# A change to a kernel

A Trainium2 kernel in raw Bass. Each change is traced through the code before it is run; then its result is given, and at the end why.

## The kernel

This version passes the check below. Parts that the changes do not touch are left out, as marked.

~~~python
import numpy as np
import concourse.bass as bass
from concourse import mybir
from contextlib import ExitStack
F32 = mybir.dt.float32
I32 = mybir.dt.int32
ALU = mybir.AluOpType
ACT = mybir.ActivationFunctionType
AX_X = mybir.AxisListType.X
P = 128
D = 64
WT = 4
G = 8
R = WT + G
CR = P * G
GH = G // 2
M8 = D + 1
PAD = 640
ZR = 32
JOIN = 4
L2_EPS = 1e-12
LN_EPS = 1e-5
SLOPE = 0.2
RSQRT_SEED = 0x5F3759DF
def wait(eng, sem, n):
    if n > 0:
        eng.wait_ge(sem, n)
def lies(count, i, ring):
    return len(range(i, count, ring))
def gnn_kernel(nc, x, src, dst, edge_weight, w1a, w2a, b1a, b2a, w1p, b1p, w2p, b2p, w1u, b1u, w2u, b2u, out):
    N = x.shape[0]
    E = src.shape[0]
    EC = E // P
    ER = E - EC * P
    NWIN = -(-E // (WT * P))
    TILES = NWIN * WT
    assert EC < TILES
    NCH = -(-N // CR)
    TAIL = N - (NCH - 1) * CR
    TG = next(g for g in range(G, 0, -1) if TAIL % g == 0 and TAIL // g <= P)
    TP = TAIL // TG
    STEPS = max(NWIN, NCH)
    EARLY = 28 * WT
    BEFORE_SCATTER = 3
    SPAN = ((1, 2, 3, 4), tuple(b % JOIN + 1 for b in range(WT)))
    JW = sum(SPAN[1])
    table = nc.dram_tensor("table", (3 * N + PAD, D), F32, kind="Internal").ap()
    state = nc.dram_tensor("state", (2 * N + PAD, D), F32, kind="Internal").ap()
    joins = nc.dram_tensor("joins", (NWIN, JW, P, P), F32, kind="Internal").ap()
    table_rows = table[0:3 * N, :].rearrange("(n a) f -> n (a f)", a=3)
    state_rows = state[0:2 * N, :].rearrange("(n a) f -> n a f", a=2)
    def chunk(rows, c):
        at = c * CR
        p, g = (TP, TG) if c == NCH - 1 else (P, G)
        return rows[at:at + p * g], p, g
    def clearing():
        at = 0
        while at < N:
            left = min(N - at, P * ZR)
            p = next(p for p in range(P, 0, -1) if left % p == 0 and left // p <= ZR)
            yield at, p, left // p
            at += left
    ctx = ExitStack()
    with ctx:
        def sb(name, shape, dt=F32, c=ctx):
            return c.enter_context(nc.sbuf_tensor(name, shape, dt))
        def pb(name, c, banks=1):
            return c.enter_context(nc.psum_tensor(name, [P, 512] if banks == 1 else [P, banks, 512], F32))
        def sem(name, c=ctx):
            return c.enter_context(nc.semaphore(name))
        node = [sb("node_src", [P, TILES], I32), sb("node_dst", [P, TILES], I32)]
        ew = sb("ew", [P, TILES])
        key = [sb(f"key{n}", [P, TILES]) for n in range(2)]
        sidx = [sb(f"sidx{n}", [P, TILES], I32) for n in range(2)]
        ident = sb("ident", [P, P])
        wz = sb("wz", [P, P])
        bz = sb("bz", [P, 1])
        bz2 = sb("bz2", [P, 1])
        cenz = sb("cenz", [P, M8])
        cen = sb("cen", [P, 2 * M8])
        wp1 = sb("wp1", [P, P])
        bp1 = sb("bp1", [P, 1])
        wp2 = sb("wp2", [P, P])
        bp2 = sb("bp2", [1, WT * D])
        ones = sb("ones", [1, P])
        wu1 = sb("wu1", [P, D])
        bu1 = sb("bu1", [P, 1])
        wu2 = sb("wu2", [P, P])
        bu2 = sb("bu2", [P, 1])
        weight_loads = []
        for t, w in ((wp1, w1p), (wp2, w2p), (wu2, w2u)):
            weight_loads += [(t[0:D, 0:D], w), (t[D:2 * D, D:2 * D], w)]
        weight_loads += [(wz[0:D, 0:D], w2a), (wz[D:2 * D, D:2 * D], w1a), (wu1[:, :], w1u)]
        for t, b in ((bp1, b1p), (bu1, b1u), (bu2, b2u)):
            for h in range(2):
                weight_loads.append((t[h * D:(h + 1) * D, 0:1], b.rearrange("(f o) -> f o", o=1)))
        weight_loads += [(bz[0:D, 0:1], b2a.rearrange("o f -> f o")), (bz[D:2 * D, 0:1], b1a.rearrange("o f -> f o"))]
        for g in range(WT):
            weight_loads.append((bp2[0:1, g * D:(g + 1) * D], b2p.rearrange("(o f) -> o f", o=1)))
        def first_edges():
            c = ExitStack()
            with c:
                XR, TR, MR = 4, 4, 3
                xg = sb("xg", [P, TILES, D], F32, c)
                xin = [sb(f"xin{s}", [P, G, D], F32, c) for s in range(XR)]
                rows2 = [sb(f"rows2_{s}", [P, G, 2, D], F32, c) for s in range(TR)]
                means = [sb(f"means{s}", [P, G], F32, c) for s in range(2)]
                zeros = sb("zeros", [P, ZR, D], F32, c)
                trash_i = sb("trash_i", [P, WT], I32, c)
                trash = [sb(f"trash{n}", [P, WT], F32, c) for n in range(2)]
                shift = [sb(f"shift{n}", [P, TILES], F32, c) for n in range(2)]
                before = [sb(f"before{n}", [P, TILES], F32, c) for n in range(2)]
                earlier = sb("earlier", [P, WT * P], F32, c)
                weigh = [[sb(f"weigh{n}_{s}", [P, sum(SPAN[n]) * P], F32, c) for s in range(2)] for n in range(2)]
                seen = [sb(f"seen{b}", [P, (b + 1) * P], F32, c) for b in range(WT)]
                ms = [sb(f"ms0_{s}", [P, WT, D], F32, c) for s in range(MR)]
                rowp = [[pb(f"rowp{n}_{s}", c) for s in range(2)] for n in range(2)]
                sums = [pb(f"sums0_{s}", c) for s in range(2)]
                prepared, masks, loaded, loaded2, keyed, padded, shifted = (sem(q) for q in (
                    "prepared", "masks", "loaded", "loaded2", "keyed", "padded", "shifted"))
                weights_in, zeroed, zeroed3 = sem("weights_in"), sem("zeroed"), sem("zeroed3")
                x_in = [sem(f"x_in{s}") for s in range(XR)]
                built = [sem(f"built{s}") for s in range(TR)]
                meaned, centred, copied = sem("meaned"), sem("centred"), sem("copied_x")
                joined = [sem(f"joined{s}") for s in range(2)]
                rows_up, weighed, counted = sem("rows_up0"), sem("weighed0"), sem("counted0")
                gated, indexed, indexed1 = sem("gated0"), sem("indexed0"), sem("indexed1")
                COARSE = EARLY // WT // 4 * 4
                RING = 12
                def arrival(k):
                    if k < COARSE:
                        return k // 4, 16 * WT * 4
                    pair = (k - COARSE) // 2
                    of = min(2, NWIN - COARSE - 2 * pair)
                    return COARSE // 4 + pair % RING, 16 * WT * (2 * (pair // RING) + of)
                gathered = [sem(f"gathered0_{q}") for q in range(COARSE // 4 + RING)]
                summed, taken, scattered = sem("summed0"), sem("taken0"), sem("scattered0")
                assert NWIN >= NCH
                order = [(0, 0)]
                done = 0
                for k in range(1, NWIN):
                    order.append((0, k))
                    while done < NWIN and (done <= k - 2 if k < BEFORE_SCATTER + 2 else done * NWIN <= k * (NWIN + 1)):
                        order.append((1, done))
                        done += 1
                order += [(1, w) for w in range(done, NWIN)]
                turn = {nk: q for q, nk in enumerate(order)}
                def block_of(n, k, b):
                    at = sum(SPAN[n][0:b])
                    return weigh[n][k % 2][:, at * P:(at + SPAN[n][b]) * P]
                with nc.Block() as block:
                    @block.sync
                    def _(sp):
                        def load_x(c):
                            of, p, g = chunk(x, c)
                            wait(sp, centred, c - XR + 1)
                            wait(sp, copied, c - XR + 1)
                            sp.dma_start(xin[c % XR][0:p, 0:g, :], of.rearrange("(g p) f -> p g f", g=g)).then_inc(x_in[c % XR], 16)
                        def store_rows(c):
                            to, p, g = chunk(table_rows[:, D:3 * D], c)
                            sp.wait_ge(centred, c + 1)
                            sp.wait_ge(copied, c + 1)
                            sp.dma_start(to.rearrange("(g p) f -> p g f", g=g),
                                         rows2[c % TR][0:p, 0:g, :, :].rearrange("p g a f -> p g (a f)")).then_inc(built[c % TR], 16)
                        def clear(rows, at, p, g, done):
                            sp.dma_start(rows[at:at + p * g, :].rearrange("(p g) f -> p g f", g=g), zeros[0:p, 0:g, :]).then_inc(done, 16)
                        sp.wait_ge(prepared, 1)
                        sp.dma_start(node[0][:, 0:EC], src[0:EC * P].rearrange("(p t) -> p t", p=P)).then_inc(loaded, 16)
                        if ER:
                            sp.dma_start(node[0][0:ER, EC:EC + 1], src[EC * P:E].rearrange("(p t) -> p t", t=1)).then_inc(loaded, 16)
                        for t, s in ((node[1], dst), (ew, edge_weight)):
                            sp.dma_start(t[:, 0:EC], s[0:EC * P].rearrange("(p t) -> p t", p=P)).then_inc(loaded2, 16)
                            if ER:
                                sp.dma_start(t[0:ER, EC:EC + 1], s[EC * P:E].rearrange("(p t) -> p t", t=1)).then_inc(loaded2, 16)
                        sp.wait_ge(prepared, 2)
                        pad = zeros[:, 0:PAD // P, :].rearrange("p r f -> p (r f)")
                        sp.dma_start(table[3 * N:3 * N + PAD, :].rearrange("(p r) f -> p (r f)", p=P), pad).then_inc(zeroed3, 16)
                        for c0 in range(XR):
                            load_x(c0)
                        for piece in clearing():
                            clear(table_rows[:, 0:D], *piece, zeroed3)
                        sp.dma_start(state[2 * N:2 * N + PAD, :].rearrange("(p r) f -> p (r f)", p=P), pad).then_inc(zeroed, 16)
                        sp.wait_ge(prepared, 3)
                        for to, of in weight_loads:
                            sp.dma_start(to, of).then_inc(weights_in, 16)
                        later = list(clearing())
                        for c0 in range(NCH):
                            store_rows(c0)
                            if c0 + XR < NCH:
                                load_x(c0 + XR)
                            if c0 % 3 == 2 and c0 // 3 < len(later):
                                clear(state_rows[:, 1, :], *later[c0 // 3], zeroed)
                        for piece in later[(NCH - 3) // 3 + 1:]:
                            clear(state_rows[:, 1, :], *piece, zeroed)
                        for s in range(TR):
                            sp.wait_ge(built[s], 16 * lies(NCH, s, TR))
                        sp.wait_ge(zeroed, 16 * (1 + len(later)))
                        sp.wait_ge(weights_in, 16 * len(weight_loads))
                    @block.gpsimd
                    def _(pool):
                        def gather(i):
                            pool.indirect_dma_start(out=xg[:, i, :], out_offset=None, in_=x[:, :],
                                                    in_offset=bass.IndirectOffsetOnAxis(ap=node[0][:, i:i + 1], axis=0),
                                                    ).then_inc(gathered[arrival(i // WT)[0]], 16)
                        def upto(k):
                            return min(EARLY + (TILES - EARLY) * k // (NWIN - 4), TILES)
                        def scatter(k):
                            pool.wait_ge(taken, k + 1)
                            pool.wait_ge(indexed, k + 1)
                            wait(pool, scattered, 16 * WT * k)
                            for b in range(WT):
                                i = k * WT + b
                                pool.indirect_dma_start(out=table[:, :], out_offset=bass.IndirectOffsetOnAxis(ap=sidx[0][:, i:i + 1], axis=0),
                                                        in_=ms[k % MR][:, b, :], in_offset=None, compute_op=ALU.add,
                                                        ).then_inc(scattered, 16)
                        pool.memset(ident[:, :], 0.0).then_inc(masks, 1)
                        pool.memset(earlier[:, :], 1.0).then_inc(masks, 1)
                        pool.wait_ge(masks, 2)
                        pool.affine_select(out=ident[:, :], in_=ident[:, :], compare_op=ALU.not_equal, fill=1.0, base=0,
                                           pattern=[[-1, P]], channel_multiplier=1).then_inc(masks, 1)
                        pool.affine_select(out=earlier[:, (WT - 1) * P:WT * P], in_=earlier[:, (WT - 1) * P:WT * P],
                                           compare_op=ALU.is_gt, fill=0.0, base=0, pattern=[[-1, P]], channel_multiplier=1
                                           ).then_inc(masks, 1)
                        pool.iota(trash_i[:, :], pattern=[[P, WT]], base=0, channel_multiplier=1).then_inc(masks, 1)
                        pool.wait_ge(loaded, 16 * (1 + (ER > 0)))
                        for i in range(EARLY):
                            gather(i)
                        pool.wait_ge(zeroed3, 16 * (1 + len(list(clearing()))))
                        for k in range(NWIN):
                            scatter(k)
                            for i in range(upto(k), upto(k + 1)):
                                gather(i)
                        pool.wait_ge(scattered, 16 * TILES)
                    @block.tensor
                    def _(pe):
                        def spread_rows(n, k):
                            q = turn[n, k]
                            if k >= 2:
                                pe.wait_ge(counted, turn[n, k - 2] + 1)
                            for b in range(WT):
                                i = k * WT + b
                                last = pe.transpose(rowp[n][k % 2][:, b * P:(b + 1) * P], key[n][:, i:i + 1].to_broadcast([P, P]),
                                                    ident[:, :])
                            last.then_inc(rows_up, 1)
                        def join(k):
                            pe.wait_ge(weighed, turn[0, k] + 1)
                            q, landed = arrival(k)
                            pe.wait_ge(gathered[q], landed)
                            wait(pe, taken, k - 1)
                            for a in range(WT):
                                for b in range(a, WT):
                                    last = pe.matmul(sums[k % 2][:, a * D:(a + 1) * D], block_of(0, k, b)[:, a * P:(a + 1) * P],
                                                     xg[:, k * WT + b, :], start=b == a, stop=b == WT - 1)
                            last.then_inc(summed, 1)
                        pe.wait_ge(masks, 5)
                        pe.wait_ge(padded, 2)
                        for n, k in order:
                            spread_rows(n, k)
                            if n == 0 and k >= 1:
                                join(k - 1)
                        join(NWIN - 1)
                    @block.scalar
                    def _(act):
                        def copy_x(c0):
                            act.wait_ge(x_in[c0 % XR], 16 * (c0 // XR + 1))
                            wait(act, built[c0 % TR], 16 * (c0 // TR))
                            act.activation(rows2[c0 % TR][:, :, 0, :], xin[c0 % XR][:, :, :], ACT.Copy).then_inc(copied, 1)
                        def take(k):
                            act.wait_ge(summed, k + 1)
                            wait(act, scattered, 16 * WT * (k - MR + 1))
                            act.activation(ms[k % MR][:, :, :].rearrange("p a f -> p (a f)"), sums[k % 2][:, 0:WT * D],
                                           ACT.Copy).then_inc(taken, 1)
                        def store_join(w):
                            act.wait_ge(weighed, turn[1, w] + 1)
                            act.dma_start(joins[w].rearrange("b p f -> p b f"), weigh[1][w % 2][:, :].rearrange("p (b f) -> p b f", f=P)
                                          ).then_inc(joined[w % 2], 16)
                        for n, k in order:
                            if n == 1:
                                store_join(k)
                                continue
                            if k >= 1:
                                take(k - 1)
                            if k < NCH:
                                copy_x(k)
                        take(NWIN - 1)
                        for s in range(2):
                            act.wait_ge(joined[s], 16 * lies(NWIN, s, 2))
                    @block.vector
                    def _(dve):
                        def build(c0):
                            s = c0 % TR
                            dve.wait_ge(x_in[c0 % XR], 16 * (c0 // XR + 1))
                            wait(dve, centred, c0 - 1)
                            dve.tensor_reduce(means[c0 % 2][:, :], xin[c0 % XR][:, :, :], AX_X, ALU.add).then_inc(meaned, 1)
                            wait(dve, built[s], 16 * (c0 // TR))
                            dve.wait_ge(meaned, c0 + 1)
                            dve.scalar_tensor_tensor(
                                out=rows2[s][:, :, 1, :], in0=means[c0 % 2][:, :].rearrange("p (g o) -> p g o", o=1).to_broadcast([P, G, D]),
                                scalar=-1.0 / D, in1=xin[c0 % XR][:, :, :], op0=ALU.mult, op1=ALU.add).then_inc(centred, 1)
                        def equal_rows(n, k):
                            q = turn[n, k]
                            dve.wait_ge(rows_up, q + 1)
                            if n == 0:
                                wait(dve, summed, k - 1)
                            else:
                                wait(dve, joined[k % 2], 16 * (k // 2))
                            for b in range(WT):
                                i, m = k * WT + b, SPAN[n][b]
                                last = dve.tensor_scalar(block_of(n, k, b), rowp[n][k % 2][:, (b + 1 - m) * P:(b + 1) * P],
                                                         key[n][:, i:i + 1], ew[:, i:i + 1], ALU.is_equal, ALU.mult)
                            last.then_inc(weighed, 1)
                            wait(dve, counted, q)
                            for b in range(WT):
                                i, m = k * WT + b, SPAN[n][b]
                                last = dve.scalar_tensor_tensor(
                                    out=seen[b][:, 0:m * P], in0=rowp[n][k % 2][:, (b + 1 - m) * P:(b + 1) * P],
                                    scalar=key[n][:, i:i + 1], in1=earlier[:, (WT - m) * P:WT * P], op0=ALU.is_equal, op1=ALU.mult,
                                    accum_out=before[n][:, i:i + 1])
                            last.then_inc(counted, 1)
                        def scatter_rows(k):
                            at = slice(k * WT, (k + 1) * WT)
                            dve.wait_ge(counted, turn[0, k] + 1)
                            dve.scalar_tensor_tensor(out=shift[0][:, at], in0=before[0][:, at], scalar=0.0, in1=shift[0][:, at],
                                                     op0=ALU.is_equal, op1=ALU.mult).then_inc(gated, 1)
                            dve.wait_ge(gated, k + 1)
                            dve.tensor_tensor(sidx[0][:, at], shift[0][:, at], trash[0][:, :], ALU.add).then_inc(indexed, 1)
                        def per_tile(t):
                            return t[:, :].rearrange("p (k b) -> p k b", b=WT)
                        for t in node:
                            dve.memset(t[:, EC:TILES], 0)
                        dve.memset(ew[:, EC:TILES], 0.0).then_inc(prepared, 1)
                        dve.memset(zeros[:, :, :], 0.0).then_inc(prepared, 1)
                        for t in (wp1, wp2, wu2, wz):
                            dve.memset(t[:, :], 0.0)
                        dve.memset(ones[:, :], 1.0)
                        dve.memset(cen[:, :], 0.0).then_inc(prepared, 1)
                        dve.memset(key[0][:, EC:TILES], 3.0 * N)
                        dve.memset(key[1][:, EC:TILES], 2.0 * N + 1).then_inc(keyed, 1)
                        dve.wait_ge(masks, 5)
                        dve.tensor_scalar(trash[0][:, :], trash_i[:, :], 3.0 * N + 1, None, ALU.add)
                        dve.tensor_scalar(trash[1][:, :], trash_i[:, :], 2.0 * N + 2, None, ALU.add).then_inc(keyed, 1)
                        dve.wait_ge(prepared, 3)
                        for h in range(2):
                            r, c0 = slice(h * D, (h + 1) * D), h * M8
                            dve.tensor_scalar(cen[r, c0:c0 + D], ident[r, h * D:(h + 1) * D], 1.0 / D, None, ALU.subtract)
                            dve.memset(cen[r, c0 + D:c0 + M8], D ** -0.5)
                            dve.tensor_scalar(cenz[r, 0:D], ident[r, h * D:(h + 1) * D], 1.0 / D, None, ALU.subtract)
                            dve.memset(cenz[r, D:M8], D ** -0.5)
                        dve.wait_ge(loaded, 16 * (1 + (ER > 0)))
                        dve.wait_ge(loaded2, 32 * (1 + (ER > 0)))
                        dve.wait_ge(keyed, 2)
                        for n, scale, first in ((0, 3.0, 0.0), (1, 2.0, 1.0)):
                            last = dve.tensor_scalar(key[n][:, 0:EC], node[1 - n][:, 0:EC], scale, first, ALU.mult, ALU.add)
                            if ER:
                                last = dve.tensor_scalar(key[n][0:ER, EC:EC + 1], node[1 - n][0:ER, EC:EC + 1], scale, first, ALU.mult, ALU.add)
                            last.then_inc(padded, 1)
                        dve.wait_ge(padded, 2)
                        for n in range(2):
                            dve.tensor_tensor(per_tile(shift[n]), per_tile(key[n]),
                                              trash[n][:, :].rearrange("p (o b) -> p o b", o=1).to_broadcast([P, NWIN, WT]),
                                              ALU.subtract).then_inc(shifted, 1)
                        dve.wait_ge(shifted, 2)
                        for n, k in order:
                            equal_rows(n, k)
                            if n == 0:
                                scatter_rows(k)
                                if k < NCH:
                                    build(k)
                        dve.wait_ge(weights_in, 16 * len(weight_loads))
                        dve.tensor_scalar(bz2[:, :], bz[:, :], SLOPE, None, ALU.mult)
                        dve.wait_ge(counted, len(order))
                        dve.scalar_tensor_tensor(out=shift[1][:, :], in0=before[1][:, :], scalar=0.0, in1=shift[1][:, :],
                                                 op0=ALU.is_equal, op1=ALU.mult).then_inc(indexed1, 1)
                        dve.wait_ge(indexed1, 1)
                        dve.tensor_tensor(per_tile(sidx[1]), per_tile(shift[1]),
                                          trash[1][:, :].rearrange("p (o b) -> p o b", o=1).to_broadcast([P, NWIN, WT]),
                                          ALU.add).then_inc(indexed1, 1)
        def second_edges():
            c = ExitStack()
            with c:
                SB, SY, SW, SM = 6, 4, 3, 3
                box = [sb(f"box{s}", [P, R, 3, D], F32, c) for s in range(SB)]
                y = [sb(f"y{s}", [P, R, D], F32, c) for s in range(SY)]
                turned_s = [sb(f"turned_s{q}", [P, 4 * P], F32, c) for q in range(3)]
                leaky = [[sb(f"leaky{s}_{q}", [P, 4 * P], F32, c) for q in range(3)] for s in range(2)]
                sq_o = sb("sq_o", [P, R, M8], F32, c)
                sq_y = sb("sq_y", [P, R, D], F32, c)
                v2 = [sb(f"v2_{s}", [P, 2, R], F32, c) for s in range(2)]
                root = [sb(f"root{s}", [P, 2, R], F32, c) for s in range(2)]
                mid = [sb(f"mid{m}", [P, 2, R], F32, c) for m in range(4)]
                weigh = [sb(f"weigh_in{s}", [P, JW * P], F32, c) for s in range(SW)]
                nt_s = sb("nt_s", [P, 2 * P], F32, c)
                g1 = sb("g1", [P, 2 * P], F32, c)
                g2 = [sb(f"g2_{s}", [P, WT * D], F32, c) for s in range(2)]
                ms = [sb(f"ms1_{s}", [P, WT, D], F32, c) for s in range(SM)]
                turned_p = [pb(f"turned_p{s}", c) for s in range(2)]
                z_p = [pb(f"z_p{s}", c) for s in range(2)]
                o_p = pb("o_p", c, 2)
                ffn = pb("ffn", c)
                ffo = pb("ffo", c)
                gathered = [sem(f"gathered1_{s}") for s in range(SB)]
                loaded = [sem(f"loaded1_{s}") for s in range(SB)]
                joined = [sem(f"joined1_{s}") for s in range(SW)]
                stored = [sem(f"stored1_{s}") for s in range(SY)]
                HALVES = WT // JOIN
                scattered = [sem(f"scattered1_{h}") for h in range(HALVES)]
                multiplied, turned, turned_in, z_up, sloped, leaked, o_up = (sem(f"{q}1") for q in (
                    "multiplied", "turned", "turned_in", "z_up", "sloped", "leaked", "o_up"))
                squared, summed_o, squared_y, summed_y, guarded, chain, scaled, added, normed = (sem(f"{q}1") for q in (
                    "squared", "summed_o", "squared_y", "summed_y", "guarded", "chain", "scaled", "added", "normed"))
                nt_up, nt_in, mixed, gelu1, mixed2, gelu2, summed, taken, preset = (sem(f"{q}1") for q in (
                    "nt_up", "nt_in", "mixed", "gelu1", "mixed2", "gelu2", "summed", "taken", "preset"))
                ROUNDS = NWIN + 6
                def wide(t):
                    return t.rearrange("p (g o) -> p g o", o=1).to_broadcast([P, R, D])
                def banks(t, width):
                    return t[:, :, 0:R // 2 * M8].rearrange("p b (g f) -> p b g f", g=R // 2)[:, :, :, 0:width]
                def halves(t):
                    return t.rearrange("p (b g) f -> p b g f", b=2)
                with nc.Block() as block:
                    @block.sync
                    def _(sp):
                        def load(i):
                            s = i % SB
                            wait(sp, added, i - SB + 1)
                            rows, p, g = chunk(table_rows, i)
                            sp.dma_start(box[s][0:p, WT:WT + g, :, :].rearrange("p g a f -> p g (a f)"),
                                         rows.rearrange("(g p) f -> p g f", g=g)).then_inc(loaded[s], 16)
                        def load_join(i):
                            wait(sp, summed, i - SW + 1)
                            sp.dma_start(weigh[i % SW][:, :].rearrange("p (b f) -> p b f", f=P), joins[i].rearrange("b p f -> p b f")).then_inc(joined[i % SW], 16)
                        def store(i):
                            sp.wait_ge(normed, i + 1)
                            rows, p, g = chunk(state_rows[:, 0, :], i)
                            sp.dma_start(rows.rearrange("(g p) f -> p g f", g=g), y[i % SY][0:p, WT:WT + g, :]
                                         ).then_inc(stored[i % SY], 16)
                        for i in range(NWIN + 7):
                            if i < NWIN:
                                load(i)
                            if 0 <= i - 6 < NWIN:
                                load_join(i - 6)
                            if 0 <= i - 7 < NWIN:
                                store(i - 7)
                        for s in range(SY):
                            sp.wait_ge(stored[s], 16 * lies(NWIN, s, SY))
                    @block.gpsimd
                    def _(pool):
                        def gather(i, h):
                            if h == 0:
                                wait(pool, added, i - SB + 1)
                            for b in range(JOIN * h, JOIN * (h + 1)):
                                at = i * WT + b
                                pool.indirect_dma_start(out=box[i % SB][:, b, :, :].rearrange("p a f -> p (a f)"), out_offset=None,
                                                        in_=table_rows[:, :],
                                                        in_offset=bass.IndirectOffsetOnAxis(ap=node[1][:, at:at + 1], axis=0),
                                                        ).then_inc(gathered[i % SB], 16)
                        def scatter(k, h):
                            if h == 0:
                                pool.wait_ge(taken, k + 1)
                                wait(pool, scattered[HALVES - 1], 16 * JOIN * k)
                            else:
                                pool.wait_ge(scattered[h - 1], 16 * JOIN * (k + 1))
                            for b in range(JOIN * h, JOIN * (h + 1)):
                                at = k * WT + b
                                pool.indirect_dma_start(out=state[:, :], out_offset=bass.IndirectOffsetOnAxis(ap=sidx[1][:, at:at + 1], axis=0),
                                                        in_=ms[k % SM][:, b, :], in_offset=None, compute_op=ALU.add,
                                                        ).then_inc(scattered[h], 16)
# ... lines 468 to 488 left out
                        def products(i, q):
                            n = 3 * i + q
                            pe.wait_ge(turned_in, n + 1)
                            wait(pe, leaked, n - 1)
                            pe.matmul(z_p[n % 2][:, :], wz[:, :], turned_s[q][:, :], start=True, stop=True).then_inc(z_up, 1)
# ... lines 494 to 503 left out
                        def turn_neighbours(i):
                            pe.wait_ge(normed, i + 1)
                            wait(pe, nt_in, i)
                            for q in range(2):
                                last = pe.transpose(ffn[:, q * P:(q + 1) * P], y[i % SY][:, 2 * q:2 * q + 2, :].rearrange("p a f -> p (a f)"),
                                                    ident[:, :])
                            last.then_inc(nt_up, 1)
                        def first_product(i):
                            pe.wait_ge(nt_in, i + 1)
                            wait(pe, gelu1, i)
                            pe.matmul(ffn[:, 2 * P:4 * P], wp1[:, :], nt_s[:, :], start=True, stop=True).then_inc(mixed, 1)
                        def second_product(i):
                            pe.wait_ge(gelu1, i + 1)
                            wait(pe, gelu2, i)
                            pe.matmul(ffo[:, 0:WT * D], ones[:, :], bp2[:, :], start=True, stop=False)
                            for q in range(2):
                                last = pe.matmul(ffo[:, q * P:(q + 1) * P], g1[:, q * P:(q + 1) * P], wp2[:, :],
                                                 start=False, stop=q == 1)
                            last.then_inc(mixed2, 1)
                        def join(i):
                            pe.wait_ge(joined[i % SW], 16 * (i // SW + 1))
                            pe.wait_ge(gelu2, i + 1)
                            wait(pe, taken, i)
                            for a in range(WT):
                                until = a // JOIN * JOIN + JOIN
                                for b in range(a, until):
                                    at = sum(SPAN[1][0:b]) + a % JOIN
                                    last = pe.matmul(ffo[:, (WT + a) * D:(WT + a + 1) * D], weigh[i % SW][:, at * P:(at + 1) * P],
                                                     g2[i % 2][:, b * D:(b + 1) * D], start=b == a, stop=b == until - 1)
                            last.then_inc(summed, 1)
                        def of(t, lag, what, *more):
                            if 0 <= t - lag < NWIN:
                                what(t - lag, *more)
# ... lines 537 to 551 left out
                        def evict(i, q):
                            act.wait_ge(turned, 3 * i + q + 1)
                            wait(act, z_up, 3 * (i - 1) + q + 1)
                            act.activation(turned_s[q][:, :], turned_p[(3 * i + q) % 2][:, :], ACT.Copy).then_inc(turned_in, 1)
                        def slope(i, q):
                            act.wait_ge(z_up, 3 * i + q + 1)
                            wait(act, o_up, 2 * (i - 1))
                            act.activation(leaky[i % 2][q][:, :], z_p[(3 * i + q) % 2][:, :], ACT.Identity, bias=bz2[:, 0:1], scale=SLOPE
                                           ).then_inc(sloped, 1)
                        def square(i):
                            act.wait_ge(o_up, 2 * (i + 1))
                            wait(act, summed_o, i)
                            act.activation(halves(sq_o[:, :, :]), banks(o_p, M8), ACT.Square).then_inc(squared, 1)
                        def square_centred(i):
                            act.wait_ge(added, i + 1)
                            wait(act, summed_y, i)
                            act.activation(sq_y[:, :, :], y[i % SY][:, :, :], ACT.Square, scale=D ** -0.5).then_inc(squared_y, 1)
                        def neighbours_in(i):
                            act.wait_ge(nt_up, i + 1)
                            wait(act, mixed, i)
                            act.activation(nt_s[:, :], ffn[:, 0:2 * P], ACT.Copy).then_inc(nt_in, 1)
                        def first_gelu(i):
                            act.wait_ge(mixed, i + 1)
                            wait(act, mixed2, i)
                            act.activation(g1[:, :], ffn[:, 2 * P:4 * P], ACT.Gelu, bias=bp1[:, 0:1]).then_inc(gelu1, 1)
                        def second_gelu(i):
                            act.wait_ge(mixed2, i + 1)
                            wait(act, summed, i - 1)
                            act.activation(g2[i % 2][:, :], ffo[:, 0:WT * D], ACT.Gelu).then_inc(gelu2, 1)
                        def take(i):
                            act.wait_ge(summed, i + 1)
                            for h in range(HALVES):
                                wait(act, scattered[h], 16 * JOIN * (i - SM + 1))
                            act.activation(ms[i % SM][:, :, :].rearrange("p a f -> p (a f)"), ffo[:, WT * D:2 * WT * D],
                                           ACT.Copy).then_inc(taken, 1)
                        def of(t, lag, what, *more):
                            if 0 <= t - lag < NWIN:
                                what(t - lag, *more)
# ... lines 590 to 605 left out
                    def _(dve):
                        links = 0
                        def link(ins):
                            nonlocal links
                            links += 1
                            ins.then_inc(chain, 1)
                            dve.wait_ge(chain, links)
                        def multiply(i):
                            s = i % SB
                            dve.wait_ge(gathered[s], 16 * WT * (i // SB + 1))
                            dve.wait_ge(loaded[s], 16 * (i // SB + 1))
                            dve.tensor_tensor(box[s][:, :, 1, :], box[s][:, :, 1, :], box[s][:, :, 0, :], ALU.mult).then_inc(multiplied, 1)
                        def leak(i, q):
                            n = 3 * i + q
                            dve.wait_ge(sloped, n + 1)
                            dve.scalar_tensor_tensor(out=leaky[i % 2][q][:, :], in0=z_p[n % 2][:, :], scalar=bz[:, 0:1],
                                                     in1=leaky[i % 2][q][:, :], op0=ALU.add, op1=ALU.max).then_inc(leaked, 1)
                        def sum_centred(i):
                            dve.wait_ge(squared_y, i + 1)
                            dve.tensor_reduce(v2[(i + 1) % 2][:, 1, :], sq_y[:, :, :], AX_X, ALU.add).then_inc(summed_y, 1)
                        def sum_outputs(i):
                            dve.wait_ge(squared, i + 1)
                            dve.tensor_reduce(v2[i % 2][:, 0, :], sq_o[:, :, :], AX_X, ALU.add).then_inc(summed_o, 1)
                        def roots(t):
                            at = slice(0 if t - 2 < NWIN else 1, 2 if t >= 3 else 1)
                            v, r = v2[t % 2], root[t % 2]
                            if t >= 3:
                                dve.wait_ge(summed_y, t - 2)
                                dve.tensor_scalar(v[:, 1, :], v[:, 1, :], LN_EPS, None, ALU.add).then_inc(guarded, 1)
                            if t - 2 < NWIN:
                                dve.wait_ge(summed_o, t - 1)
                                dve.tensor_scalar(v[:, 0, :], v[:, 0, :], L2_EPS, None, ALU.max).then_inc(guarded, 1)
                            dve.wait_ge(guarded, min(t - 1, NWIN) + max(t - 2, 0))
                            v, r = v[:, at, :], r[:, at, :]
                            a, b, e, u = (m[:, at, :] for m in mid)
# ... lines 641 to 645 left out
                        def scale(i):
                            s = i % SY
                            wait(dve, stored[s], 16 * (i // SY))
                            wait(dve, nt_up, i - SY + 1)
                            dve.tensor_tensor(halves(y[s][:, :, :]), banks(o_p, D), halves(wide(root[i % 2][:, 0, :])), ALU.mult
                                              ).then_inc(scaled, 1)
                        def add_rows(i):
                            s = i % SY
                            dve.wait_ge(scaled, i + 1)
                            dve.tensor_tensor(y[s][:, :, :], y[s][:, :, :], box[i % SB][:, :, 2, :], ALU.add).then_inc(added, 1)
                        def normalize(i):
                            s = i % SY
                            dve.tensor_tensor(y[s][:, :, :], y[s][:, :, :], wide(root[(i + 1) % 2][:, 1, :]), ALU.mult).then_inc(normed, 1)
                        def of(t, lag, what, *more):
                            if 0 <= t - lag < NWIN:
                                what(t - lag, *more)
# ... lines 662 to 673 left out
        def last_rows():
            c = ExitStack()
            with c:
                SP_, SY, SV = 8, 8, 4
                pair = [sb(f"pair{s}", [P, G, 2, D], F32, c) for s in range(SP_)]
                y = [sb(f"y2_{s}", [P, G, D], F32, c) for s in range(SY)]
                small = {q: [sb(f"{q}2_{s}", [P, G], F32, c) for s in range(SV)] for q in ("ssq", "inv", "var", "rstd")}
# ... lines 681 to 689 left out
                cen_p = [pb(f"cen_p{s}", c, 2) for s in range(2)]
                loaded = [sem(f"loaded2_{s}") for s in range(SP_)]
                stored = [sem(f"stored2_{s}") for s in range(SY)]
                two = lambda name: [sem(f"{name}_{h}") for h in range(2)]
                turned, turned_in, hid_up = two("turned2"), two("turned_in2"), two("hid_up2")
                (half_in, preset, hid_in, out_up, out_in, cen_up, squared, summed_o, guarded_o, inv_in, scaled, added, squared_y,
                 summed_y, guarded_y, rstd_in, normed) = (sem(f"{q}2") for q in (
                     "half_in", "preset", "hid_in", "out_up", "out_in", "cen_up", "squared", "summed_o", "guarded_o", "inv_in", "scaled",
                     "added", "squared_y", "summed_y", "guarded_y", "rstd_in", "normed"))
                def wide(t):
                    return t[:, :].rearrange("p (g o) -> p g o", o=1).to_broadcast([P, G, D])
                def banks(t, width):
                    return t[:, :, 0:GH * M8].rearrange("p b (g f) -> p b g f", g=GH)[:, :, :, 0:width]
                def halves(t):
                    return t.rearrange("p (b g) f -> p b g f", b=2)
                def of(t, lag, what, *more):
                    if 0 <= t - lag < NCH:
                        what(t - lag, *more)
                with nc.Block() as block:
                    @block.sync
                    def _(sp):
                        def load(i):
                            s = i % SP_
                            wait(sp, added, i - SP_ + 1)
                            rows, p, g = chunk(state_rows, i)
                            sp.dma_start(pair[s][0:p, 0:g, :, :].rearrange("p g a f -> p g (a f)"),
                                         rows.rearrange("(p g) a f -> p g (a f)", g=g)).then_inc(loaded[s], 16)
                        def store(i):
                            sp.wait_ge(normed, i + 1)
                            rows, p, g = chunk(out, i)
                            sp.dma_start(rows.rearrange("(p g) f -> p g f", g=g), y[i % SY][0:p, 0:g, :]).then_inc(stored[i % SY], 16)
                        for t in range(NCH + 10):
                            of(t, 0, load)
                            of(t, 10, store)
                        for s in range(SY):
                            sp.wait_ge(stored[s], 16 * lies(NCH, s, SY))
                    @block.gpsimd
                    def _(pool):
                        def inverse_norm(i):
                            pool.wait_ge(guarded_o, i + 1)
                            wait(pool, scaled, i - SV + 1)
                            pool.tensor_tensor(small["inv"][i % SV][:, :], small["ssq"][i % SV][:, :], mhalf[:, :], ALU.pow
                                               ).then_inc(inv_in, 1)
                        def inverse_deviation(i):
                            pool.wait_ge(guarded_y, i + 1)
                            wait(pool, normed, i - SV + 1)
                            pool.tensor_tensor(small["rstd"][i % SV][:, :], small["var"][i % SV][:, :], mhalf[:, :], ALU.pow
                                               ).then_inc(rstd_in, 1)
                        pool.memset(mhalf[:, :], -0.5).then_inc(half_in, 1)
                        pool.wait_ge(half_in, 1)
                        for t in range(NCH + 5):
                            of(t, 5, inverse_deviation)
                            of(t, 2, inverse_norm)
                    @block.tensor
                    def _(pe):
                        def turn(i, h):
                            pe.wait_ge(loaded[i % SP_], 16 * (i // SP_ + 1))
                            wait(pe, turned_in[h], i)
                            for g in range(GH):
                                last = pe.transpose(turned_p[h][:, g * P:(g + 1) * P],
                                                    pair[i % SP_][:, 2 * g + h, :, :].rearrange("p a f -> p (a f)"), ident[:, :])
                            last.then_inc(turned[h], 1)
                        def hidden(i):
                            wait(pe, hid_in, i)
                            for h in range(2):
                                pe.wait_ge(turned_in[h], i + 1)
                                pe.matmul(hid_p[h * D:(h + 1) * D, :], wu1[:, :], turned_s[i % 2][h][:, :], start=True, stop=True
                                          ).then_inc(hid_up[h], 1)
                        def output(i):
                            pe.wait_ge(hid_in, i + 1)
                            wait(pe, out_in, i)
                            pe.matmul(out_p[:, :], wu2[:, :], hid_s[i % 2][:, :], start=True, stop=True).then_inc(out_up, 1)
                        def centre(i):
# ... lines 763 to 769 left out
                            last.then_inc(cen_up, 1)
                        for t in range(NCH + 5):
                            of(t, 5, centre)
                            of(t, 1, turn, 0)
# ... lines 774 to 777 left out
                    def _(act):
                        def gelu_hidden(i):
                            for h in range(2):
                                act.wait_ge(hid_up[h], i + 1)
                            wait(act, out_up, i - 1)
                            act.activation(hid_s[i % 2][:, :], hid_p[:, :], ACT.Gelu, bias=bu1[:, 0:1]).then_inc(hid_in, 1)
                        def gelu_out(i):
                            act.wait_ge(out_up, i + 1)
                            wait(act, cen_up, i - 1)
                            act.activation(out_s[i % 2][:, :], out_p[:, :], ACT.Gelu, bias=bu2[:, 0:1]).then_inc(out_in, 1)
                        def square(i):
                            act.wait_ge(cen_up, i + 1)
                            wait(act, summed_o, i - 1)
                            act.activation(halves(sq_o[i % 2][:, :, :]), banks(cen_p[i % 2], M8), ACT.Square).then_inc(squared, 1)
                        def square_centred(i):
                            act.wait_ge(added, i + 1)
                            wait(act, summed_y, i - 1)
                            act.activation(sq_y[i % 2][:, :, :], y[i % SY][:, :, :], ACT.Square, scale=D ** -0.5).then_inc(squared_y, 1)
                        def evict(i, h):
                            act.wait_ge(turned[h], i + 1)
                            wait(act, hid_up[h], i - 1)
                            act.activation(turned_s[i % 2][h][:, :], turned_p[h][:, :], ACT.Copy).then_inc(turned_in[h], 1)
                        act.activation(hid_s[0][:, 0:1], ident[:, 0:1], ACT.Gelu).then_inc(preset, 1)
                        act.wait_ge(preset, 1)
                        for t in range(NCH + 6):
                            of(t, 3, gelu_out)
                            of(t, 4, square)
# ... lines 805 to 809 left out
                    def _(dve):
                        def sum_outputs(i):
                            dve.wait_ge(squared, i + 1)
                            wait(dve, inv_in, i - SV + 1)
                            dve.tensor_reduce(small["ssq"][i % SV][:, :], sq_o[i % 2][:, :, :], AX_X, ALU.add).then_inc(summed_o, 1)
                        def guard_outputs(i):
                            ssq = small["ssq"][i % SV]
                            dve.wait_ge(summed_o, i + 1)
                            dve.tensor_scalar(ssq[:, :], ssq[:, :], L2_EPS, None, ALU.max).then_inc(guarded_o, 1)
                        def scale(i):
                            s = i % SY
                            dve.wait_ge(inv_in, i + 1)
                            dve.wait_ge(cen_up, i + 1)
                            wait(dve, stored[s], 16 * (i // SY))
                            dve.tensor_tensor(halves(y[s][:, :, :]), banks(cen_p[i % 2], D), halves(wide(small["inv"][i % SV])),
                                              ALU.mult).then_inc(scaled, 1)
                        def add_rows(i):
                            s = i % SY
                            dve.wait_ge(scaled, i + 1)
                            dve.wait_ge(loaded[i % SP_], 16 * (i // SP_ + 1))
                            dve.wait_ge(turned[1], i + 1)
                            dve.tensor_tensor(y[s][:, :, :], y[s][:, :, :], pair[i % SP_][:, :, 0, :], ALU.add).then_inc(added, 1)
                        def sum_centred(i):
                            dve.wait_ge(squared_y, i + 1)
                            wait(dve, rstd_in, i - SV + 1)
                            dve.tensor_reduce(small["var"][i % SV][:, :], sq_y[i % 2][:, :, :], AX_X, ALU.add).then_inc(summed_y, 1)
                        def guard_variance(i):
                            var = small["var"][i % SV]
                            dve.wait_ge(summed_y, i + 1)
                            dve.tensor_scalar(var[:, :], var[:, :], LN_EPS, None, ALU.add).then_inc(guarded_y, 1)
                        def normalize(i):
                            s = i % SY
                            dve.wait_ge(rstd_in, i + 1)
                            dve.wait_ge(squared_y, i + 1)
                            dve.tensor_tensor(y[s][:, :, :], y[s][:, :, :], wide(small["rstd"][i % SV]), ALU.mult).then_inc(normed, 1)
                        for t in range(NCH + 8):
                            of(t, 6, sum_centred)
                            of(t, 5, add_rows)
# ... lines 848 to 855 left out
_INS = ['x', 'src', 'dst', 'edge_weight', 'L0_gnn_W1', 'L0_gnn_W2', 'L0_gnn_b1', 'L0_gnn_b2', 'L1_gnn_W1p', 'L1_gnn_b1p',
        'L1_gnn_W2p', 'L1_gnn_b2p', 'L1_gnn_W1u', 'L1_gnn_b1u', 'L1_gnn_W2u', 'L1_gnn_b2u']
def kernel(**inputs):
    import numpy as _np
    import concourse.bacc as _bacc
    from concourse import mybir as _mybir
    from concourse.bass_utils import run_bass_kernel_spmd as _run
    nc = _bacc.Bacc("TRN2", target_bir_lowering=False, num_devices=1)
    arrays, args = {}, []
    for name in _INS:
        a = _np.ascontiguousarray(inputs[name])
        arrays[f"in_{name}"] = a
        args.append(nc.dram_tensor(f"in_{name}", a.shape, _mybir.dt.from_np(a.dtype), kind="ExternalInput").ap())
    args.append(nc.dram_tensor("out_0", arrays["in_x"].shape, _mybir.dt.float32, kind="ExternalOutput").ap())
    gnn_kernel(nc, *args)
    r = _run(nc, [arrays], core_ids=[0])
    return r.results[0]["out_0"]
~~~

## The check

Each version is built for the chip and then run in the instruction-level simulator with its race detector on. The run must end, and the outputs must be finite and agree with the reference within bounds. A version can fail by a data race, a semaphore race, a deadlock, NaN or inf, wrong values, a read of memory that it has not written, or a refusal by the build. The simulator fills memory that was never written with NaN and refuses most reads of bytes that still belong to an earlier tile.

## Change 1, to the kernel above

~~~diff
--- before.py
+++ after.py
@@ -41,6 +41,8 @@
     TP = TAIL // TG
     STEPS = max(NWIN, NCH)
     EARLY = 28 * WT
+    PICK = 4
+    PICKED = TILES - PICK * WT
     BEFORE_SCATTER = 3
     SPAN = ((1, 2, 3, 4), tuple(b % JOIN + 1 for b in range(WT)))
     JW = sum(SPAN[1])
@@ -131,9 +133,10 @@
                     if k < COARSE:
                         return k // 4, 16 * WT * 4
                     pair = (k - COARSE) // 2
-                    of = min(2, NWIN - COARSE - 2 * pair)
+                    of = min(2, NWIN - PICK - COARSE - 2 * pair)
                     return COARSE // 4 + pair % RING, 16 * WT * (2 * (pair // RING) + of)
                 gathered = [sem(f"gathered0_{q}") for q in range(COARSE // 4 + RING)]
+                picked = [sem(f"picked{w}") for w in range(PICK)]
                 summed, taken, scattered = sem("summed0"), sem("taken0"), sem("scattered0")
                 assert NWIN >= NCH
                 order = [(0, 0)]
@@ -162,6 +165,11 @@
                             sp.wait_ge(copied, c + 1)
                             sp.dma_start(to.rearrange("(g p) f -> p g f", g=g),
                                          rows2[c % TR][0:p, 0:g, :, :].rearrange("p g a f -> p g (a f)")).then_inc(built[c % TR], 16)
+                        def pick(p):
+                            _, rows = nc.values_load_multi_w_load_instructions(
+                                node[0][p:p + 1, PICKED:TILES], engines=(mybir.EngineType.SP,), min_val=0, max_val=N - 1)
+                            for b in range(PICK * WT):
+                                sp.dma_start(xg[p:p + 1, PICKED + b, :], x[bass.ds(rows[b], 1), :]).then_inc(picked[b // WT], 16)
                         def clear(rows, at, p, g, done):
                             sp.dma_start(rows[at:at + p * g, :].rearrange("(p g) f -> p g f", g=g), zeros[0:p, 0:g, :]).then_inc(done, 16)
                         sp.wait_ge(prepared, 1)
@@ -188,6 +196,8 @@
                             store_rows(c0)
                             if c0 + XR < NCH:
                                 load_x(c0 + XR)
+                            for p in range(P * c0 // (NCH - 8), min(P * (c0 + 1) // (NCH - 8), P)):
+                                pick(p)
                             if c0 % 3 == 2 and c0 // 3 < len(later):
                                 clear(state_rows[:, 1, :], *later[c0 // 3], zeroed)
                         for piece in later[(NCH - 3) // 3 + 1:]:
@@ -203,7 +213,7 @@
                                                     in_offset=bass.IndirectOffsetOnAxis(ap=node[0][:, i:i + 1], axis=0),
                                                     ).then_inc(gathered[arrival(i // WT)[0]], 16)
                         def upto(k):
-                            return min(EARLY + (TILES - EARLY) * k // (NWIN - 4), TILES)
+                            return min(EARLY + (PICKED - EARLY) * k // (NWIN - PICK - 4), PICKED)
                         def scatter(k):
                             pool.wait_ge(taken, k + 1)
                             pool.wait_ge(indexed, k + 1)
@@ -244,8 +254,11 @@
                             last.then_inc(rows_up, 1)
                         def join(k):
                             pe.wait_ge(weighed, turn[0, k] + 1)
-                            q, landed = arrival(k)
-                            pe.wait_ge(gathered[q], landed)
+                            if k >= NWIN - PICK:
+                                pe.wait_ge(picked[k - NWIN + PICK], 16 * WT * P)
+                            else:
+                                q, landed = arrival(k)
+                                pe.wait_ge(gathered[q], landed)
                             wait(pe, taken, k - 1)
                             for a in range(WT):
                                 for b in range(a, WT):
~~~

### Trace

1. The hunks, in order.
   - Constants: `PICK = 4`, `PICKED = TILES - PICK * WT`.
   - `arrival`: the bound on `of` drops by `PICK`. Four semaphores `picked[0..3]` are added.
   - `pick(p)` on the sync queue: reads `node[0][p, PICKED:TILES]` into registers, then issues 16 row DMAs from `x` to `xg[p, PICKED + b, :]`, each adding 16 to `picked[b // WT]`.
   - The sync chunk loop: calls to `pick`, spread over `c0`.
   - `upto`: the gpsimd gathers end at `PICKED`.
   - `join`: the last four windows wait on `picked` at `16 * WT * P` instead of on `gathered`.

2. Sizes. `N` and `E` are not printed. `second_edges` loads and stores `chunk(.., i)` for every `i < NWIN`, and only `NCH - 1` receives the tail shape, so the passing code implies NWIN equal to NCH. `COARSE` is 28. NWIN = NCH = 98 serves as a trial value: TILES = 392 and PICKED = 376, with windows 94 to 97 picked.

3. Does every partition get picked exactly once? `range(P * c0 // (NCH - 8), min(P * (c0 + 1) // (NCH - 8), P))` has divisor 90. At c0 = 0 it is range(0, 1), at c0 = 1 range(1, 2), at c0 = 45 range(64, 65), and at c0 = 89 range(126, 128). At c0 = 90 the start is 128 and the end is capped at 128, so it is empty. The ends meet without gaps, and 128 partitions result for any NCH above 8.

4. Does the wait count match? One `pick` puts four DMAs on each `picked[w]`, since b // 4 runs from 0 to 3. Over 128 partitions that is 512 DMAs, or 8192. The wait is `16 * WT * P` = 16 × 4 × 128 = 8192. The Trainium skill on DMA warns that partial increments from several DMAs sharing a semaphore can fill an intermediate count. Here the wait is for the whole total, so no subset of completions satisfies it. No other instruction increments these semaphores.

5. Are the node indices in SBUF before the registers are loaded? The sync queue issues the DMA into `node[0]` itself, but issue is not completion, and it has no direct `loaded` wait. The first `pick` follows `store_rows(0)`, which executes `sp.wait_ge(centred, c + 1)`. The vector engine increments `centred` in `build`, after `dve.wait_ge(loaded, 16 * (1 + (ER > 0)))`. The full load therefore precedes `centred`, which precedes the register read. Padding entries come from `dve.memset(t[:, EC:TILES], 0)`, covered by `prepared`, and the ER column load is part of the `loaded` total. Nobody writes `node` afterwards. This ordering holds through the vector engine.

6. Bounds. Padding is 0 and real sources are node numbers, so `min_val=0, max_val=N - 1` fits. `bass.ds(rows[b], 1)` gives a [1, 64] source against the [1, 64] slice `xg[p:p+1, PICKED + b, :]`, F32 on both sides, with no cast or transpose. The Trainium skill lists plain copies as legal from the sync queue. Each descriptor count is tiny against 65,535.

7. Do the values equal what the gather wrote? The gather placed `x[node[0][p, i]]` in `xg[p, i, :]`. The pick uses columns PICKED + b with register b taken from the same column and partition. The same rows arrive. The remaining gathers touch columns below PICKED, so the two writers are disjoint.

8. Gather range. `upto(0)` is 112. At k = 45, (376 − 112) × 45 // 90 = 132, giving 244. At k = 90 it is 376, and afterwards it stays capped. All 376 tiles are issued. Does window k always precede `scatter(k)`? The lead is about 28 − 24k/90 windows: 16 at k = 45 and 4 at k = 90. A pair wait needs at most two windows, so the queue does not block on itself.

9. Ring of gather semaphores. Pair 0 (windows 28, 29) waits for 128 on slot 7. The last gathered pair is (93 − 28) // 2 = 32, on ring slot 8, round 2. There `of = min(2, 98 − 4 − 28 − 64)` = 2, so the wait is 16 × 4 × 6 = 384, with pairs 8, 20 and 32 contributing 128 each. An odd remainder would give `of` = 1, matching one issued window. Could a later lap fill an earlier wait? Lap two for pair 0 starts at window 52, tile 208. `upto(33)` is 112 + 264 × 33 // 90 = 208, so tile 208 first issues in the trip with k = 33, after `taken` reaches 34. Windows 28 and 29 are then joined. The slope is smaller than before (264/90 against 280/94), so the new schedule enters each lap no earlier.

10. Does removing late gathers strand a waiter? `join` is the only printed user of `gathered`, and its branch switches at `k >= NWIN - PICK`: index `picked[0]` at k = 94 and `picked[3]` at 97. This agrees with b // WT. `arrival` is no longer called for those windows.

11. Deadlock across engines. The last pick is at c0 = 89, after `centred` and `copied` reach 90. These need `copy_x(89)`, preceded by `take(88)`, hence joins through 88 only, all fed by gpsimd. Picks wait for no consumer of windows 94 to 97. Sync loads of x for c0 + 4 are issued before the picks of that trip. The sync queue is slowed but always advances.

12. Is `xg` held until the picks land, and are slots reused? The columns are never recycled inside the block, and tensor joins wait for all 8192 before reading. Those joins come before `take` and the final scatter, so no pick can remain in flight when `second_edges` takes over the space. `xg` does not grow. Semaphores rise by four: the visible total is roughly 140 against the 256 on the core, of which some are reserved.

13. Registers. Sixteen values per call, 128 calls, on one engine. Dynamic addressing adds temporaries. Whether allocation spans the calls cannot be read from the text; the low-level layer allocates registers by itself, and each call's values die before the next call. The Trainium skill does not say how large a register file or a semaphore's maximum is; 8192 exceeds the trial kernel's 6272 on `scattered`. These remain the uncertain points.

14. Weighing. Ordering, counts, coverage and progress all close. The riskiest new access is the register read of `node[0]` on the sync queue, closed by `sp.wait_ge(centred, c + 1)` behind the vector engine's `loaded` wait; the product read is closed by `pe.wait_ge(picked[k - NWIN + PICK], 16 * WT * P)`. The residual risk is a build refusal over registers. The forecast is a pass.

Verdict before the run: it passes the check (chance of passing: 76 in 100).

### Result

The version passed the check.

## Why change 1 passed

A near version deadlocked:

~~~text
DeadlockException: Deadlock detected!
simulate(): machine quiescent with 5 timeline(s) still parked — deadlock:
  Core 0: ACT waits for PE, PE waits for PL, PL waits for ACT.
  Core 0: ACT is stuck at I-35087 (EventSemaphore, just before kernel.py:284): summed0 (Sem152) is 88 and must be >= 89. PE I-34179 (Matmult, kernel.py:265) would add 1, but comes 10 instructions after I-34169, where PE is stuck; 9 more instructions would add to it.
  Core 0: PE is stuck at I-34169 (EventSemaphore, just before kernel.py:265): gathered0_13 (Sem142) is 368 and must be >= 384. PL I-31945 (DMACopy, kernel.py:212) would add 16, but comes 10 instructions after I-31930, where PL is stuck.
[cut]
~~~

From that version to this one:

~~~diff
--- before.py
+++ after.py
@@ -214,5 +214,5 @@
                                                     ).then_inc(gathered[arrival(i // WT)[0]], 16)
                         def upto(k):
-                            return min(EARLY + (PICKED - EARLY) * k // (NWIN - 4), PICKED)
+                            return min(EARLY + (PICKED - EARLY) * k // (NWIN - PICK - 4), PICKED)
                         def scatter(k):
                             pool.wait_ge(taken, k + 1)
~~~

The place where the near version broke was the pace of the gathers. A pair's semaphore in `join` waits for both windows, so before `scatter(k)` with even k from 28 to 92, Pool must have issued 4(k+2) tiles. `scatter(k)` starts with `pool.wait_ge(taken, k + 1)`, which needs `join(k)`.

The near run fits the trial NWIN = 98. `gathered0_13` at 384 is pair 30, windows 88 and 89, so 360 tiles are needed. With divisor `(NWIN - 4)`, `upto(88)` is 112 + 264 × 88 // 94 = 359. Tile 359 is missing, hence 368, 16 short. Its gather comes after `scatter(88)`, which likely is where PL is parked, waiting for ACT. ACT waits for `summed0` at 89, and PE for the tile.

`return min(EARLY + (PICKED - EARLY) * k // (NWIN - PICK - 4), PICKED)` gives 370 at k = 88. At k = 90 it gives 376 against 368, and at k = 92 376 against 376, exactly enough. The rule comes from the code: every gather that a join waits for must be issued ahead of Pool's wait on that join.

The picks close separately: 512 DMAs make 8192 per window, and `centred` orders the register reads after the loads.

The trace in hindsight. The forecast was right, and step 8 decided it: 4 windows of lead at k = 90. It stops there; the lead falls to 376/4 − 92 = 2 at k = 92, exactly what the pair needs.

Step 10 is false in "only printed user of `gathered`": `gather` also increments it, though `join` is the only printed waiter. The other recounted figures hold, including 208 at k = 33 and 139 semaphores for "roughly 140".

Step 14 ranked the `node[0]` read as the riskiest new access; the near run broke at the pace instead. Step 2's 98 was a trial value; the near message fits it, since 97 would give 358 and 99 would give 360 at k = 88. The pass settles step 13's doubts about registers and the 8192 count for the build and simulator only; the chip was not run.

To carry over. When a change takes work off the end of a queue whose issue is paced by its consumers, recompute the pacing formula at the last trips against what each grouped wait needs, counting every tile of the group.
